# Transposed source one-hots built from a DRAM copy of the low byte of the sorted list, broadcast to all partitions, in place of PE transposes

A Trainium2 kernel in raw Bass, reviewed for correctness before it was run.

## The reference

~~~python
import numpy as np
import jax
import jax.numpy as jnp
def _softmax(x, axis=-1):
    return jax.nn.softmax(x, axis=axis)
def _gelu(x):
    return jax.nn.gelu(x, approximate=True)
def _silu(x):
    return jax.nn.silu(x)
def _sigmoid(x):
    return jax.nn.sigmoid(x)
def _layernorm(x, axis=-1, eps=1e-05):
    m = jnp.mean(x, axis=axis, keepdims=True)
    v = jnp.var(x, axis=axis, keepdims=True)
    return (x - m) / jnp.sqrt(v + eps)
def _scatter_add(tgt, idx, src, axis=0):
    return tgt.at[idx].add(src)
def _segment_sum(src, seg, n):
    return jax.ops.segment_sum(src, seg, n)
kernel_name = 'mk_gnn_resnorm_d1_gnn_r8_3e2c7a'
def setup_inputs(seed: int=0):
    np.random.seed(seed)
    _w = jnp.asarray
    def _rec_inputs():
        import jax
        import jax.numpy as jnp
        _gk = jax.random.key(seed)
        x = -0.000202 + 1 * jax.random.normal(jax.random.fold_in(_gk, 1), (12500, 128), jnp.float32)
        _s = jax.random.randint(jax.random.fold_in(_gk, 2), (200000,), 0, 12500, jnp.int32)
        _d = jax.random.randint(jax.random.fold_in(_gk, 3), (200000,), 0, 12500, jnp.int32)
        _loop = jnp.arange(12500, dtype=jnp.int32)
        src = jnp.concatenate([_s, _d, _loop])
        dst = jnp.concatenate([_d, _s, _loop])
        _o = jnp.argsort(dst, stable=True)
        src = src[_o]
        dst = dst[_o]
        return (x, src, dst)
    x, src, dst = _rec_inputs()
    def _L0_gnn_setup():
        import jax, jax.numpy as jnp
        import numpy as np
        N_NODES = 6250
        N_EDGES = 100000
        DIM = 128
        ATTN_DIM = 64
        key = jax.random.key(seed)
        ks = jax.random.split(key, 8)
        X = jax.random.normal(ks[0], (N_NODES, DIM), dtype=jnp.float32)
        edge_index = jax.random.randint(ks[1], (2, N_EDGES), 0, N_NODES, dtype=jnp.int64)
        s = 1.0 / np.sqrt(DIM)
        sa = 1.0 / np.sqrt(ATTN_DIM)
        Wq = jax.random.uniform(ks[2], (DIM, ATTN_DIM), jnp.float32, -s, s)
        Wk = jax.random.uniform(ks[3], (DIM, ATTN_DIM), jnp.float32, -s, s)
        Wphi = jax.random.uniform(ks[4], (ATTN_DIM,), jnp.float32, -sa, sa)
        Wy_w = jax.random.uniform(ks[5], (DIM, DIM), jnp.float32, -s, s)
        Wy_b = jax.random.uniform(ks[6], (DIM,), jnp.float32, -s, s)
        We = jax.random.uniform(ks[7], (ATTN_DIM, DIM), jnp.float32, -sa, sa)
        return {'X': X, 'edge_index': edge_index, 'Wq': Wq, 'Wk': Wk, 'Wphi': Wphi, 'Wy_w': Wy_w, 'Wy_b': Wy_b, 'We': We}
    _L0_gnn_all = _L0_gnn_setup()
    _L0_gnn_in = {k: v for k, v in _L0_gnn_all.items() if k in ('Wq', 'Wk', 'Wphi', 'Wy_w', 'Wy_b', 'We')}
    del _L0_gnn_all
    return {'x': x, 'src': src, 'dst': dst, 'L0_gnn_Wq': _L0_gnn_in['Wq'], 'L0_gnn_Wk': _L0_gnn_in['Wk'], 'L0_gnn_Wphi': _L0_gnn_in['Wphi'], 'L0_gnn_Wy_w': _L0_gnn_in['Wy_w'], 'L0_gnn_Wy_b': _L0_gnn_in['Wy_b'], 'L0_gnn_We': _L0_gnn_in['We']}
def reference(x, src, dst, L0_gnn_Wq, L0_gnn_Wk, L0_gnn_Wphi, L0_gnn_Wy_w, L0_gnn_Wy_b, L0_gnn_We):
    import jax
    import jax.numpy as jnp
    def _L0_gnn_ref(X, edge_index, Wq, Wk, Wphi, Wy_w, Wy_b, We):
        import jax, jax.numpy as jnp
        import numpy as np
        N_NODES = 6250
        N_EDGES = 100000
        DIM = 128
        ATTN_DIM = 64
        N = X.shape[0]
        src, dst = (edge_index[0], edge_index[1])
        q = (X @ Wq)[src]
        k = (X @ Wk)[dst]
        e = jnp.tanh(q + k)
        scores = e @ Wphi
        scores = scores - jnp.max(scores)
        exp_scores = jnp.exp(scores)
        denom = jax.ops.segment_sum(exp_scores, src, num_segments=N)
        alpha = exp_scores / (denom[src] + 1e-09)
        vy = (X @ Wy_w + Wy_b)[dst]
        ve = e @ We
        msg = alpha[:, None] * (vy + ve)
        out = jax.ops.segment_sum(msg, src, num_segments=N)
        return out
    edge_index = jnp.stack([src, dst])
    x = _layernorm(x + _L0_gnn_ref(x, edge_index, L0_gnn_Wq, L0_gnn_Wk, L0_gnn_Wphi, L0_gnn_Wy_w, L0_gnn_Wy_b, L0_gnn_We), axis=-1)
    return x
_drawn_inputs = setup_inputs
def setup_inputs(seed=0):
    import zlib
    import numpy as np
    out = dict(_drawn_inputs(seed))
    spreads = {}
    factors = {}
    for name, (base, spread) in spreads.items():
        noise = np.random.default_rng([zlib.crc32(name.encode()), seed]).standard_normal(out[name].shape)
        drawn = base * np.exp(spread * noise) if base else spread * noise
        out[name] = jnp.asarray(drawn.astype(out[name].dtype))
    for name, factor in factors.items():
        out[name] = (out[name] * factor).astype(out[name].dtype)
    return out
~~~

## The kernel before

This version passed the check below.

Parts that the change does not touch are left out, as marked.

~~~python
import concourse.bass as bass
from concourse import mybir
from contextlib import ExitStack
PARTS = 128
COLS = 64
UNIT = 4
PAIR = 2
UNITS_PER_PAIR = PAIR * PARTS // UNIT
UNITS_PER_ROW = COLS // UNIT
UNITS_PER_TILE = PARTS // UNIT
CHUNK = 16
PAIRS_PER_CHUNK = CHUNK // PAIR
LOOSE_BOUND = 30.0
FAR = 65536.0
SKIP = float(1 << 21)
ENGINES = ("sync", "gpsimd", "vector", "scalar", "tensor")
class Line:
    def __init__(self, engine, sem):
        self.engine, self.sem, self.n = engine, sem, 0
    def after(self):
        if self.n:
            self.engine.wait_ge(self.sem, self.n)
# ... lines 23 to 25 left out
def gnn_program(nc, x, src, dst, Wq, Wk, Wphi, Wy_w, Wy_b, We, out):
    f32, i32, u32 = mybir.dt.float32, mybir.dt.int32, mybir.dt.uint32
    bf16, f16 = mybir.dt.bfloat16, mybir.dt.float16
    ALU, ACT, AX = mybir.AluOpType, mybir.ActivationFunctionType, mybir.AxisListType
    N, D = x.shape
    E = src.shape[0]
    A = Wq.shape[1]
    NB = -(-N // PARTS)
    LAST = N - (NB - 1) * PARTS
    NT = -(-E // PARTS)
    EW = E // PARTS
    EREST = E - EW * PARTS
    ROW = A + D
    SUMS = D + A + 1
    SLOT = ROW + A + 1
    TPG = min(NT, PARTS * COLS // PARTS, (PARTS * COLS - NB * (UNIT - 1)) // PARTS)
    NG = -(-NT // TPG)
    g_tiles = [min(TPG, NT - g * TPG) for g in range(NG)]
    max_units = (E + NG * NB * (UNIT - 1)) // UNIT
    max_pairs = (max_units + NB * (UNITS_PER_PAIR - 1)) // UNITS_PER_PAIR
    NP = -(-max_pairs // PAIRS_PER_CHUNK) * PAIRS_PER_CHUNK
    NTS = NP * PAIR
    LU = NTS * UNITS_PER_TILE
    MAPC = 16
    assert NP <= PARTS * MAPC and N + 1 < 1 << 14 and NB * (UNIT - 1) < PARTS * COLS // 2
    NBL = 8
    NBH = -(-NB // NBL)
    assert TPG * NBL <= 512
    PB = 512 // NB
    GB = 4
    NE = NB + 1
    UPG = PARTS * UNITS_PER_ROW
    NQ = -(-NB // GB)
    XR = 4
    TX = 4
    MANY = 1 << 20
    NHC = -(-TPG // CHUNK)
    UNIT_BITS, UPP_BITS = UNIT.bit_length() - 1, UNITS_PER_PAIR.bit_length() - 1
    assert UNIT == 1 << UNIT_BITS and UNITS_PER_PAIR == 1 << UPP_BITS
    table = nc.dram_tensor("table", (N + 1, ROW), f32).ap()
    slist = nc.dram_tensor("sorted_list", (LU, UNIT), i32).ap()
    ctx = ExitStack()
    def sb(where, name, shape, dt):
        return where.enter_context(nc.sbuf_tensor(name, shape, dt))
    def sem(name):
        return ctx.enter_context(nc.semaphore(name))
    with ctx:
        bank = [ctx.enter_context(nc.psum_tensor(f"bank{i}", [PARTS, 512], f32)) for i in range(8)]
        row1 = sb(ctx, "row_1_to_128", [PARTS, PARTS], f32)
        part = sb(ctx, "partition_number", [PARTS, 1], f32)
        row1c = sb(ctx, "row_1_to_128_chunk", [PARTS, PARTS, CHUNK], bf16)
        identf = sb(ctx, "identity_f32", [PARTS, PARTS], f32)
        identb = sb(ctx, "identity_bf16", [PARTS, PARTS], bf16)
        before = sb(ctx, "before", [PARTS, PARTS], bf16)
        before_far = sb(ctx, "before_far", [PARTS, PARTS], bf16)
# ... lines 81 to 87 left out
        BOUND, NSHIFT, RMAX, GMAX, EPS9, TMP = (stat[:, i:i + 1] for i in range(6))
        passes = sb(ctx, "passes", [1, 1], i32)
        used = sb(ctx, "pairs_used", [1, 1], i32)
        q3 = sb(ctx, "q_parts", [PARTS, NB * 3 * A], bf16)
        bmap = sb(ctx, "pair_blocks", [PARTS, 2, MAPC], i32)
        q3v = q3[:, :].rearrange("p (b s f) -> p b s f", s=3, f=A)
        fences = {k: sem(f"fence_{k}") for k in ENGINES}
        def fence(e, name, n):
            e.drain().then_inc(fences[name], 1)
            for other in ENGINES:
                if other != name:
                    e.wait_ge(fences[other], n)
        def spread(col, n, m):
            return col.rearrange("p (a m) -> p a m", a=1).to_broadcast([PARTS, n, m])
        sort, early = ExitStack(), ExitStack()
# ... lines 103 to 120 left out
        ZU = max(z for z in range(1, 65) if LU // PARTS % z == 0)
# ... lines 122 to 136 left out
        COUNT, TURNED = [bank[4], bank[5]], [bank[6], bank[7]]
        GPS = -(-NG // (NQ + XR + 2))
        STEPS = max(-(-(NG + 3) // GPS), NQ + XR + 2)
# ... lines 140 to 147 left out
        def sync_early(e):
# ... lines 149 to 157 left out
            e.dma_start(web[A:A + 1, :], Wy_b.rearrange("(a n) -> a n", a=1)).then_inc(weights_loaded, 16)
            e.dma_start(phi[:, :], Wphi.rearrange("(a n) -> a n", a=1).to_broadcast([PARTS, A])).then_inc(weights_loaded, 16)
            e.wait_ge(row0_made, 1)
            e.dma_start(table[0:1, :], row0[:, :]).then_inc(row0_stored, 16)
# ... lines 162 to 176 left out
        def gpsimd_early(e):
            e.iota(row1[:, :], [[1, PARTS]], base=1, channel_multiplier=0, allow_small_or_imprecise_dtypes=True).then_inc(iotas_made, 1)
            e.iota(part[:, :], [[0, 1]], base=1, channel_multiplier=1, allow_small_or_imprecise_dtypes=True).then_inc(iotas_made, 1)
            e.iota(row1c[:, :, :], [[1, PARTS], [0, CHUNK]], base=1, channel_multiplier=0,
                   allow_small_or_imprecise_dtypes=True).then_inc(iotas_made, 1)
# ... lines 182 to 186 left out
        ALL_EDGES = 16 * (4 if EREST else 2)
        def vector_early(e, line):
# ... lines 189 to 202 left out
            line.after()
            e.tensor_scalar(passes[:, :], BOUND[0:1, :], LOOSE_BOUND, 1.0, ALU.is_ge, ALU.add).then_inc(consts_made, 1)
            line.did(e.memset(row0[:, :], 0.0))
            line.after()
            line.did(e.tensor_scalar(row0[:, 0:A], phi[0:1, :], 0.0, 60.0, ALU.is_lt, ALU.mult))
            line.after()
            e.tensor_scalar(row0[:, 0:A], row0[:, 0:A], -30.0, None, ALU.add).then_inc(row0_made, 1)
            S_, D_ = srcs[:, :], dsts[:, :]
            e.wait_ge(edges_loaded, ALL_EDGES)
# ... lines 212 to 226 left out
            e.wait_ge(rec_hi_int, 1)
            e.tensor_scalar(D_, D_, 2047, None, ALU.bitwise_and).then_inc(rec_lo_int, 1)
            if g_tiles[-1] < TPG:
                line.did(e.memset(counts[:, NG - 1, :], 0.0))
            for i in range(STEPS):
# ... lines 232 to 248 left out
                for g in groups_of(i, 0):
# ... lines 250 to 257 left out
                    e.tensor_tensor(hotl[:, g % 3, :, 0:T], spread(blk_lo[:, a:a + T], NBL, T), rowt[:, 0:NBL, 0:T],
                                    ALU.is_equal).then_inc(hots_made, 1)
        def scalar_early(e):
            def table_x(i):
                r0, r1 = N * i // TX, N * (i + 1) // TX
                e.dma_start(table[1 + r0:1 + r1, A:ROW], x[r0:r1, :]).then_inc(table_x_stored, 16)
            e.wait_ge(block_int, 1)
            e.activation(blk[:, :], tmp, ACT.Copy).then_inc(block_made, 1)
            e.wait_ge(high_int, 1)
            e.activation(blk_hi[:, :], high, ACT.Copy).then_inc(high_made, 1)
            e.wait_ge(edges_loaded, ALL_EDGES)
            e.activation(dsts[:, :], dsts[:, :], ACT.Copy, scale=256.0, bias=257.0).then_inc(dst_scaled, 1)
            e.wait_ge(rec_hi_int, 1)
            e.activation(rec_hi[:, :], tmp, ACT.Copy)
# ... lines 272 to 274 left out
            for i in range(STEPS):
                k = i - (XR - 1)
                if 0 <= k < NQ:
                    n = q_split(k)[1]
                    e.wait_ge(x_turned, k + 1)
                    if k >= 2:
                        e.wait_ge(kq_made, k - 1)
                    e.activation(xT[:, k % 2, 0:n * PARTS], bank[k % 2][:, 0:n * PARTS], ACT.Copy).then_inc(xT_made, 1)
                k = i - XR
                if 0 <= k < NQ:
# ... lines 285 to 287 left out
                    if k >= XR:
                        e.wait_ge(k_stored[k % XR], x_loads(k - XR))
                        e.wait_ge(rest_made, k - XR + 1)
                        e.wait_ge(q0_made, k - XR + 1)
                    e.activation(kst[:, k % XR, 0:n, :], kq, ACT.Copy).then_inc(kst_made, 1)
                    e.wait_ge(kst_made, k + 1)
                    for w0, w, r in [(0, whole, PARTS)] * (whole > 0) + [(whole, 1, LAST)] * (whole < n):
                        r0 = 1 + (b0 + w0) * PARTS
                        e.dma_start(table[r0:r0 + (w - 1) * PARTS + r, 0:A].rearrange("(b p) f -> p b f", p=r),
                                    kst[0:r, k % XR, w0:w0 + w, 0:A]).then_inc(k_stored[k % XR], 16)
                    e.activation(q3v[:, b0:b0 + n, 0, :], kst[:, k % XR, 0:n, A:2 * A], ACT.Copy).then_inc(q0_made, 1)
                k = i - (XR + 1)
                if 0 <= k < NQ:
                    b0, n, _ = q_split(k)
                    e.wait_ge(rest_made, k + 1)
                    e.activation(q3v[:, b0:b0 + n, 1, :], rest[:, k % 2, 0:n, :], ACT.Copy).then_inc(q1_made, 1)
                for j in range(i * GPS, (i + 1) * GPS):
                    g = j - 3
                    if 0 <= g < NG:
                        T = g_tiles[g]
# ... lines 308 to 310 left out
                        e.activation(counts[0:T, g, :].rearrange("t (h l) -> t h l", l=NBL),
                                     TURNED[g % 2][0:T, 0:NBL * NBH].rearrange("t (l h) -> t h l", h=NBH), ACT.Copy).then_inc(counts_out, 1)
                    g = j - 1
                    if 0 <= g < NG:
                        T = g_tiles[g]
                        e.wait_ge(tiles_counted, g + 1)
                        if g >= 2:
                            e.wait_ge(counts_turned, g - 1)
                        e.activation(tiles_of[:, g % 2, 0:T * NBL], COUNT[g % 2][0:NBH, 0:T * NBL], ACT.Copy).then_inc(tiles_out, 1)
                if 1 <= i <= TX:
                    table_x(i - 1)
                if i == 0:
                    e.wait_ge(zeros_made, 1)
                    e.dma_start(slist.rearrange("(p r a) u -> p r (a u)", p=PARTS, a=ZU),
                                spread(zeros[:, :], LU // PARTS // ZU, ZU * UNIT)).then_inc(list_zeroed, 16)
            for i in range(STEPS, TX + 1):
                table_x(i - 1)
            e.wait_ge(list_zeroed, 16)
        def tensor_early(e):
            e.wait_ge(consts_made, 1)
            for i in range(STEPS):
# ... lines 332 to 352 left out
                for j in range(i * GPS, (i + 1) * GPS):
                    g = j - 3
                    if 0 <= g < NG:
                        T = g_tiles[g]
# ... lines 357 to 364 left out
                    if 0 <= g < NG:
                        T, C = g_tiles[g], COUNT[g % 2]
# ... lines 367 to 395 left out
        TOTS, BASES = [bank[6], bank[0]], [bank[7], bank[1]]
        COLB, TOT, BASE = bank[4], bank[6], bank[7]
        GH = 512 // (2 * UNITS_PER_ROW)
        DEST = bank[0:4]
# ... lines 400 to 405 left out
        PLANS = [(n, g0, min(PB, NG - g0)) for n, g0 in enumerate(range(0, NG, PB))]
        cstart, cunit, cupto, cdelta, cstep = (colf[:, i, :] for i in range(5))
        def v3(ap, m):
            return ap[:, 0:m * NB].rearrange("p (g b) -> p g b", b=NB)
        def gpsimd_plan(e):
# ... lines 411 to 414 left out
        def scalar_plan(e):
            for n, g0, m in PLANS:
                k = n % 2
                e.wait_ge(totals_sum, n + 1)
                if n >= 2:
                    e.wait_ge(starts_made, n - 1)
                    e.wait_ge(units_out, n - 1)
                e.activation(toti[:, k, 0:m, :], v3(TOTS[k], m), ACT.Copy, bias=float(UNIT - 1)).then_inc(totals_out, 1)
                e.wait_ge(units_int, n + 1)
                e.activation(units[:, g0:g0 + m, :], toti[:, k, 0:m, :], ACT.Copy).then_inc(units_out, 1)
                e.wait_ge(base_split, n + 1)
                e.activation(base[0:TPG, :, g0:g0 + m, :], basei[0:TPG, k, 1:3, 0:m, :], ACT.Copy).then_inc(base_out, 1)
        def tensor_plan(e):
            for n, g0, m in PLANS:
# ... lines 429 to 455 left out
        def vector_plan(e, line):
            e.memset(starts[:, :, 0:1], 0.0).then_inc(starts_zeroed, 1)
            e.wait_ge(starts_zeroed, 1)
            for n, g0, m in PLANS:
# ... lines 460 to 470 left out
                e.scalar_tensor_tensor(basei[0:TPG, k, 0, 0:m, :], starts[0:TPG, g0:g0 + m, 0:NB], float(UNIT), v3(BASES[k][0:TPG, :], m),
                                       ALU.mult, ALU.add).then_inc(base_int_made, 1)
                e.wait_ge(base_int_made, n + 1)
                e.tensor_scalar(basei[0:TPG, k, 1, 0:m, :], basei[0:TPG, k, 0, 0:m, :], -PARTS, None, ALU.bitwise_and)
                e.tensor_scalar(basei[0:TPG, k, 2, 0:m, :], basei[0:TPG, k, 0, 0:m, :], PARTS - 1, None, ALU.bitwise_and).then_inc(base_split, 1)
            e.wait_ge(cols_turned, 1)
            line.did(e.tensor_copy(cstart[0:NE], COLB[0:NE, 0:NG]))
# ... lines 478 to 558 left out
        PLV, PLA = [bank[0], bank[1], bank[2], bank[7]], [bank[3], bank[4]]
        OUTP = [bank[5], bank[6]]
# ... lines 561 to 569 left out
        def batches(g, c):
            T = min(g_tiles[g], (c + 1) * CHUNK)
# ... lines 572 to 611 left out
        def vector_sort(e, line):
# ... lines 613 to 618 left out
            for what, g, c in sort_steps():
# ... lines 620 to 624 left out
                if what == "records":
# ... lines 626 to 628 left out
                    e.tensor_tensor(hotc[:, k, :, 0:m], spread(pcol[:, g % 2, cols], COLS, m), row1c[:, 0:COLS, 0:m],
                                    ALU.is_equal).then_inc(cols_made, 1)
                    e.tensor_tensor(hotr[:, k, :, 0:m], spread(prow[:, g % 2, cols], PARTS, m), row1c[:, :, 0:m], ALU.is_equal)
                    e.wait_ge(cols_made, n + 1)
# ... lines 633 to 643 left out
                elif what == "hot":
                    if g >= 2:
                        e.wait_ge(placed_for_vector, vector_batches_to(g - 2, c))
                    e.tensor_tensor(hot[:, g % 2, c, :, 0:m], spread(blk[:, a:a + m], NB, m), rowbc[:, :, 0:m], ALU.is_equal).then_inc(hots_ready, 1)
                elif what == "merge":
                    e.wait_ge(high_out, g + 1)
                    e.tensor_tensor(sortd[:, g, :], shi[:, :], OUTP[g % 2][:, COLS:2 * COLS], ALU.add).then_inc(group_merged, 1)
                elif what == "split":
                    T = g_tiles[g]
# ... lines 653 to 660 left out
                    line.did(e.tensor_scalar(prow[:, g % 2, 0:T], prc[:, 0, 0:T], 1.0, None, ALU.add))
                    e.tensor_scalar(pcol[:, g % 2, 0:T], prc[:, 1, 0:T], 1.0, None, ALU.add).then_inc(places_split, 1)
        def scalar_sort(e):
            e.wait_ge(near_made, 1)
            for what, g, c in sort_steps():
# ... lines 666 to 689 left out
                elif what == "add" and c == chunks_in(g) - 1:
                    e.wait_ge(records_added, n + 1)
                    if g >= 1:
                        e.wait_ge(group_merged, g)
                    e.activation(shi[:, :], OUTP[g % 2][:, 0:COLS], ACT.Copy, scale=2048.0).then_inc(high_out, 1)
        def tensor_sort(e):
            for what, g, c in sort_steps():
                n = chunk_no(g, c)
                k = n % 2
                if what == "place":
                    for t0, mt, by_scalar in batches(g, c):
                        if by_scalar:
                            b = scalar_batch[g, t0]
                            P = PLA[b % 2]
                            if b >= 2:
                                e.wait_ge(relus_done, relu_ends[b - 2][1])
                        else:
                            b = vector_batch[g, t0]
                            P = PLV[b % 4]
                            if b >= 4:
                                e.wait_ge(places_reduced, b - 3)
                        for t in range(t0, t0 + mt):
# ... lines 712 to 715 left out
                            e.wait_ge(hots_ready, n + 1)
                            made = e.matmul(o, before_far[:, :], hot[:, g % 2, c, :, t - c * CHUNK], start=False, stop=True)
                        made.then_inc(placed_for_scalar if by_scalar else placed_for_vector, 1)
                elif what == "add":
                    T, O = g_tiles[g], OUTP[g % 2]
                    e.wait_ge(high_records, n + 1)
                    e.wait_ge(low_records, n + 1)
                    if g >= 2:
                        e.wait_ge(group_merged, g - 1)
                    for t in range(min(CHUNK, T - c * CHUNK)):
                        made = e.matmul(O[:, 0:2 * COLS], hotr[:, k, :, t], recc[:, k, :, :, t], start=c + t == 0, stop=c * CHUNK + t == T - 1)
                    made.then_inc(records_added, 1)
        def gpsimd_sort(e):
            for g in range(NG):
                e.wait_ge(group_merged, g + 1)
                for j in range(UNITS_PER_ROW):
                    o = g * UNITS_PER_ROW + j
                    e.indirect_dma_start(slist, bass.IndirectOffsetOnAxis(ap=dest[:, o:o + 1].bitcast(u32), axis=0),
                                         sortd[:, g, j * UNIT:(j + 1) * UNIT], None, bounds_check=LU - 1, oob_is_err=False).then_inc(units_moved, 16)
            e.wait_ge(units_moved, 16 * UNITS_PER_ROW * NG)
        late.close()
        sort.close()
        main = ExitStack()
        sums = sb(main, "block_sums", [PARTS, NB * SUMS], f32)
        lists = ExitStack()
        gidx = sb(lists, "dst_rows", [PARTS, NTS], i32)
        lo = sb(lists, "src_in_block", [PARTS, NTS], bf16)
        lof = sb(lists, "src_in_block_f32", [PARTS, NTS], f32)
        score = sb(lists, "scores", [PARTS, NTS], f32)
        RING = 6
        slot = sb(lists, "gathered", [PARTS, RING, PAIR, SLOT], f32)
        oh = sb(lists, "src_onehots", [PARTS, 2, PARTS, CHUNK], bf16)
        ohT = sb(lists, "src_onehots_T", [PARTS, 3, PAIR * PARTS], bf16)
        ohw = sb(lists, "weighted_onehots", [PARTS, 3, PAIR, PARTS], f32)
        ephi = sb(lists, "e_times_phi", [PARTS, 2, PAIR, A], f32)
        wexp = sb(lists, "edge_weight", [PARTS, 4, PAIR], f32)
        rows_sb = sums[:, 0:-(-NTS // PARTS) * PARTS]
        vi = score[:, :].bitcast(i32)
        NR = -(-NTS // PARTS)
        rw, rrest = NTS // PARTS, NTS % PARTS
        half = NR // 2 * PARTS
        LB = [bank[4], bank[5], bank[6], bank[7]]
        LOADS = list(range(0, NR, 4))
        rows_cleared, list_loaded = sem("rows_cleared"), sem("list_loaded")
        rows_float_vector, rows_float_scalar = sem("rows_float_vector"), sem("rows_float_scalar")
        list_turned, list_out_vector, list_out_scalar, low_kept = sem("list_turned"), sem("list_out_vector"), sem("list_out_scalar"), sem("low_kept")
        def sync_lists(e):
            flat = slist.rearrange("(t a) u -> t (a u)", a=UNITS_PER_TILE)
            if rrest:
                e.wait_ge(rows_cleared, 1)
                e.dma_start(rows_sb[0:rrest, rw * PARTS:NR * PARTS].bitcast(i32), flat[rw * PARTS:NTS, :]).then_inc(list_loaded, 16)
            if rw:
                e.dma_start(rows_sb[:, 0:rw * PARTS].rearrange("p (k e) -> p k e", e=PARTS).bitcast(i32),
                            flat[0:rw * PARTS, :].rearrange("(k p) e -> p k e", p=PARTS)).then_inc(list_loaded, 16)
            e.wait_ge(row0_stored, 16)
        LIST_DMAS = 16 * ((rrest > 0) + (rw > 0))
        def list_width(i):
            return min(min(4, NR - i) * PARTS, NTS - i * PARTS)
        def vector_lists(e, line):
            if rrest:
                e.memset(rows_sb[:, rw * PARTS:NR * PARTS], 0.0).then_inc(rows_cleared, 1)
            e.wait_ge(list_loaded, LIST_DMAS)
            e.tensor_copy(rows_sb[:, half:], rows_sb[:, half:].bitcast(i32)).then_inc(rows_float_vector, 1)
            for n, i in enumerate(LOADS):
                if n % 2 == 0:
                    w = list_width(i)
                    e.wait_ge(list_turned, n + 1)
                    e.tensor_copy(vi[:, i * PARTS:i * PARTS + w], LB[n % 4][:, 0:w]).then_inc(list_out_vector, 1)
            e.wait_ge(list_out_vector, (len(LOADS) + 1) // 2)
            e.wait_ge(list_out_scalar, len(LOADS) // 2)
            line.did(e.tensor_scalar(gidx[:, :], vi, 8, None, ALU.logical_shift_right))
            line.after()
            e.tensor_scalar(vi, vi, 255, None, ALU.bitwise_and).then_inc(low_kept, 1)
            e.wait_ge(low_kept, 1)
            line.did(e.tensor_copy(lo[:, :], vi))
            line.did(e.memset(slot[:, :, :, SLOT - 1:SLOT], 1.0))
        def scalar_lists(e):
            e.wait_ge(list_loaded, LIST_DMAS)
            if half:
                e.activation(rows_sb[:, 0:half], rows_sb[:, 0:half].bitcast(i32), ACT.Copy).then_inc(rows_float_scalar, 1)
            for n, i in enumerate(LOADS):
                if n % 2:
                    w = list_width(i)
                    e.wait_ge(list_turned, n + 1)
                    e.activation(vi[:, i * PARTS:i * PARTS + w], LB[n % 4][:, 0:w], ACT.Copy).then_inc(list_out_scalar, 1)
            e.wait_ge(low_kept, 1)
            e.activation(lof[:, :], vi, ACT.Copy)
            e.wait_ge(table_x_stored, 16 * TX)
        def tensor_lists(e):
            e.wait_ge(rows_float_vector, 1)
            if half:
                e.wait_ge(rows_float_scalar, 1)
            for n, i in enumerate(LOADS):
                if n >= 4:
                    if n % 2:
                        e.wait_ge(list_out_scalar, n // 2 - 1)
                    else:
                        e.wait_ge(list_out_vector, n // 2 - 1)
                for j in range(min(4, NR - i)):
                    made = e.transpose(LB[n % 4][:, j * PARTS:(j + 1) * PARTS], rows_sb[:, (i + j) * PARTS:(i + j + 1) * PARTS], identf[:, :])
                made.then_inc(list_turned, 1)
        gathered = [sem(f"gathered_{i}") for i in range(RING)]
        sums_cleared_vector, sums_cleared_pool, onehots_made = sem("sums_cleared_vector"), sem("sums_cleared_pool"), sem("src_onehots_made")
        turned, turned_out, added_qk, tanh_made = sem("turned"), sem("turned_out"), sem("added_qk"), sem("tanh_made")
        times_phi, scored, weights_made, weighted = sem("times_phi"), sem("scored"), sem("weights_made"), sem("weighted")
        totalled, accumulated = sem("totalled"), sem("accumulated")
        row_max, core_max, shift_made, eps_made = sem("row_max"), sem("core_max"), sem("shift_made"), sem("eps_made")
        steps_over = {k: sem(f"steps_over_{k}") for k in ENGINES}
        arrive = {k: sem(f"pass_over_{k}") for k in ENGINES if k != "sync"}
        leave = {k: sem(f"pass_next_{k}") for k in ENGINES if k != "sync"}
        pass_sems = [*gathered, sums_cleared_vector, sums_cleared_pool, onehots_made, turned, turned_out, added_qk, tanh_made, times_phi, scored,
                     weights_made, weighted, totalled, accumulated, row_max, core_max, shift_made, eps_made, *steps_over.values()]
        QK, OT, SM = [bank[0], bank[1]], [bank[2], bank[3]], [bank[4], bank[5]]
        H3 = NB * SUMS // 3
        sure_pairs = -(-E // (PAIR * PARTS))
        NC = NP // PAIRS_PER_CHUNK
        FIRST_ASKED = min(NC, -(-sure_pairs // PAIRS_PER_CHUNK) + 1)
        TAIL = 6
        CUTS = [0, *(c * PAIRS_PER_CHUNK for c in range(FIRST_ASKED, NC + 1)), NP + TAIL]
        def block_registers(e, name):
            return [e.alloc_register(f"{name}{i}") for i in range(PAIRS_PER_CHUNK)]
        def load_blocks(e, regs, which, p):
            p_, c_ = p // MAPC, p % MAPC
            e.load(regs, bmap[p_:p_ + 1, which, c_:c_ + PAIRS_PER_CHUNK])
        def in_parts(e, part_of_pass, used_pairs, landed):
            part_of_pass(CUTS[0], CUTS[1])
            def more(i):
# ... lines 843 to 846 left out
                if i == len(CUTS) - 2:
                    part_of_pass(CUTS[i], CUTS[i + 1])
                    more(i + 1)
                    return
                with e.If(used_pairs > CUTS[i] - PAIRS_PER_CHUNK):
                    part_of_pass(CUTS[i], CUTS[i + 1])
                    more(i + 1)
                if landed:
                    with e.Else():
                        landed(CUTS[i])
            more(1)
        def gpsimd_steps(e, first, end):
            if first == 0:
                e.memset(sums[:, H3:2 * H3], 0.0).then_inc(sums_cleared_pool, 1)
            for p in range(first, min(end, NP)):
                r = p % RING
                if p >= RING:
                    e.wait_ge(totalled, p - RING + 1)
                for j in range(PAIR):
                    t = p * PAIR + j
                    e.indirect_dma_start(slot[:, r, j, 0:ROW], None, table,
                                         bass.IndirectOffsetOnAxis(ap=gidx[:, t:t + 1].bitcast(u32), axis=0)).then_inc(gathered[r], 16)
        def gpsimd_landed(e, end):
            for r in range(RING):
                uses = len(range(r, min(end, NP), RING))
                if uses:
                    e.wait_ge(gathered[r], 16 * PAIR * uses)
        def tensor_steps(e, regs, first, end):
            for step in range(first, end):
                p = step - 1
                if 0 <= p < NP:
                    c, k = p // PAIRS_PER_CHUNK, p // PAIRS_PER_CHUNK % 2
                    O = OT[p % 2][:, 0:PARTS].bitcast(bf16)
                    e.wait_ge(onehots_made, c + 1)
                    if p >= 2:
                        e.wait_ge(turned_out, p - 1)
                    for j in range(PAIR):
                        made = e.transpose(O[:, j * PARTS:(j + 1) * PARTS], oh[:, k, :, (p * PAIR + j) % CHUNK], identb[:, :])
                    made.then_inc(turned, 1)
                p = step - 2
                if 0 <= p < NP:
                    if p % PAIRS_PER_CHUNK == 0:
                        load_blocks(e, regs, 0, p)
                    K, r = QK[p % 2], p % RING
                    e.wait_ge(gathered[r], 16 * PAIR * (p // RING + 1))
                    if p >= 2:
                        e.wait_ge(tanh_made, p - 1)
                    e.matmul(K[:, 0:PAIR * A], identf[:, :], slot[:, r, :, 0:A], start=True, stop=False)
                    e.wait_ge(turned_out, p + 1)
                    for j in range(PAIR):
                        for s_ in range(3):
                            b = e.snap(regs[p % PAIRS_PER_CHUNK], min_val=0, max_val=(NB - 1) * 3 * A)
                            made = e.matmul(K[:, j * A:(j + 1) * A], ohT[:, p % 3, j * PARTS:(j + 1) * PARTS],
                                            q3[:, bass.ds(b + s_ * A, A)], start=False, stop=s_ == 2 and j == PAIR - 1)
                    made.then_inc(added_qk, 1)
                p = step - 5
                if 0 <= p < NP:
                    r = p % RING
                    e.wait_ge(weighted, p + 1)
                    if p >= 2:
                        e.wait_ge(accumulated, p - 1)
                    for j in range(PAIR):
                        made = e.matmul(SM[p % 2][:, 0:SUMS], ohw[:, p % 3, j, :], slot[:, r, j, A:SLOT], start=j == 0, stop=j == PAIR - 1)
                    made.then_inc(totalled, 1)
        def scalar_steps(e, first, end):
            for step in range(first, end):
                p = step - 1
                if 0 <= p < NP:
                    e.wait_ge(turned, p + 1)
                    if p >= 3:
                        e.wait_ge(added_qk, p - 2)
                    e.activation(ohT[:, p % 3, :], OT[p % 2][:, 0:PARTS].bitcast(bf16), ACT.Copy).then_inc(turned_out, 1)
                p = step - 2
                if 0 <= p < NP:
                    r = p % RING
                    e.wait_ge(added_qk, p + 1)
                    e.activation(slot[:, r, :, ROW:ROW + A], QK[p % 2][:, 0:PAIR * A].rearrange("p (j f) -> p j f", f=A),
                                 ACT.Tanh).then_inc(tanh_made, 1)
                p = step - 3
                if 0 <= p < NP:
                    e.wait_ge(scored, p + 1)
                    if p >= 4:
                        e.wait_ge(weighted, p - 3)
                    e.activation(wexp[:, p % 4, :], score[:, p * PAIR:(p + 1) * PAIR], ACT.Exp, bias=NSHIFT).then_inc(weights_made, 1)
        def vector_steps(e, regs, first, end):
            if first == 0:
                e.memset(sums[:, 0:H3], 0.0).then_inc(sums_cleared_vector, 1)
                e.memset(sums[:, 2 * H3:NB * SUMS], 0.0).then_inc(sums_cleared_vector, 1)
                if FIRST_ASKED < NC:
                    e.memset(score[:, (FIRST_ASKED - 1) * CHUNK:NTS], -1e30)
            for step in range(first, end):
                p = step
                if p < NP and p % PAIRS_PER_CHUNK == 0:
                    c = p // PAIRS_PER_CHUNK
                    if c >= 2:
                        e.wait_ge(turned, (c - 1) * PAIRS_PER_CHUNK)
                    e.tensor_tensor(oh[:, c % 2, :, :], spread(lo[:, c * CHUNK:(c + 1) * CHUNK], PARTS, CHUNK), row1c[:, :, :],
                                    ALU.is_equal).then_inc(onehots_made, 1)
                p = step - 3
                if 0 <= p < NP:
                    r, k = p % RING, p % 2
                    e.wait_ge(tanh_made, p + 1)
                    if p >= 2:
                        e.wait_ge(scored, p - 1)
                    e.tensor_tensor(ephi[:, k], slot[:, r, :, ROW:ROW + A], spread(phi[:, :], PAIR, A), ALU.mult).then_inc(times_phi, 1)
                    e.wait_ge(times_phi, p + 1)
                    e.tensor_reduce(score[:, p * PAIR:(p + 1) * PAIR], ephi[:, k], AX.X, ALU.add).then_inc(scored, 1)
                p = step - 6
                if 0 <= p < NP:
                    if p % PAIRS_PER_CHUNK == 0:
                        load_blocks(e, regs, 1, p)
                    b = e.snap(regs[p % PAIRS_PER_CHUNK], min_val=0, max_val=(NB - 1) * SUMS)
                    e.wait_ge(totalled, p + 1)
                    if p == 0:
                        e.wait_ge(sums_cleared_vector, 2)
                        e.wait_ge(sums_cleared_pool, 1)
                    else:
                        e.wait_ge(accumulated, p)
                    e.tensor_tensor(sums[:, bass.ds(b, SUMS)], sums[:, bass.ds(b, SUMS)], SM[p % 2][:, 0:SUMS], ALU.add).then_inc(accumulated, 1)
                p = step - 4
                if 0 <= p < NP:
                    e.wait_ge(weights_made, p + 1)
                    if p >= 3:
                        e.wait_ge(totalled, p - 2)
                    for j in range(PAIR):
                        t = p * PAIR + j
                        made = e.tensor_scalar(ohw[:, p % 3, j, :], row1[:, :], lof[:, t:t + 1], wexp[:, p % 4, j:j + 1], ALU.is_equal, ALU.mult)
# ... lines 974 to 991 left out
        FB = 2
        FX, FR = 4, 3
# ... lines 994 to 1007 left out
        TT, NUM = [bank[0], bank[1]], [bank[2], bank[3]]
        TE = A + 1
        NF = -(-NB // FB)
# ... lines 1011 to 1063 left out
        def scalar_final(e):
            for step in range(NF + 5):
                i = step - 2
                if 0 <= i < NF:
# ... lines 1068 to 1072 left out
                    e.activation(tT[:, s, 0:n, 0, :], ttv[:, :, 0, :], ACT.Copy)
                    e.activation(tT[0:TE, s, 0:n, 1, :], ttv[0:TE, :, 1, :], ACT.Copy).then_inc(sumsT_made, 1)
                i = step - 4
                if 0 <= i < NF:
# ... lines 1077 to 1082 left out
        def vector_final(e, line):
# ... lines 1084 to 1088 left out
            for step in range(NF + 5):
# ... lines 1090 to 1121 left out
                if 0 <= i < NF:
# ... lines 1123 to 1129 left out
                    made.then_inc(normed, 1)
                i = step - 4
                if 0 <= i < NF:
                    n, r = f_split(i)[1], i % FR
# ... lines 1134 to 1142 left out
        def _(e):
            sync_early(e)
            fence(e, "sync", 1)
            fence(e, "sync", 2)
            fence(e, "sync", 3)
            sync_lists(e)
            fence(e, "sync", 4)
            rounds, used_pairs = pass_count(e, "sync")
            with e.Fori(0, rounds):
                over(e, "sync")
                for s in arrive.values():
                    e.wait_ge(s, 1)
                for s in (*arrive.values(), *pass_sems):
                    e.sem_clear(s)
                for s in leave.values():
                    e.sem_inc(s, 1)
            sync_final(e)
        @block.gpsimd
        def _(e):
# ... lines 1162 to 1167 left out
            fence(e, "gpsimd", 4)
            rounds, used_pairs = pass_count(e, "gpsimd")
            with e.Fori(0, rounds):
                in_parts(e, lambda first, end: gpsimd_steps(e, first, end), used_pairs, lambda end: gpsimd_landed(e, end))
                over(e, "gpsimd")
                e.wait_ge(row_max, 1)
# ... lines 1174 to 1236 left out
_INS = ["x", "src", "dst", "L0_gnn_Wq", "L0_gnn_Wk", "L0_gnn_Wphi", "L0_gnn_Wy_w", "L0_gnn_Wy_b", "L0_gnn_We"]
def kernel(**inputs):
# ... lines 1239 to 1243 left out
    for name in _INS:
        a = np.ascontiguousarray(inputs[name])
        arrays[f"in_{name}"] = a
        args.append(nc.dram_tensor(f"in_{name}", a.shape, mybir.dt.from_np(a.dtype), kind="ExternalInput").ap())
    shape = arrays["in_x"].shape
    args.append(nc.dram_tensor("out", shape, mybir.dt.float32, kind="ExternalOutput").ap())
# ... lines 1250 to 1253 left out
~~~

## The change

The main loop needs, for each tile of 128 edges, a one-hot matrix with the source node on the partitions. The new version stores the low byte of the sorted list in DRAM as bf16 rows. For each chunk of 16 tiles, the sync queue broadcasts one 2048-element row to all partitions, and a single VectorE compare against the partition number makes the transposed one-hots. This removes the PE transposes, their PSUM banks and the ScalarE evacuation from the inner loop.

~~~diff
--- before.py
+++ after.py
@@ -63,8 +63,9 @@
     UNIT_BITS, UPP_BITS = UNIT.bit_length() - 1, UNITS_PER_PAIR.bit_length() - 1
     assert UNIT == 1 << UNIT_BITS and UNITS_PER_PAIR == 1 << UPP_BITS
     table = nc.dram_tensor("table", (N + 1, ROW), f32).ap()
     slist = nc.dram_tensor("sorted_list", (LU, UNIT), i32).ap()
+    lolist = nc.dram_tensor("src_in_block_list", (NTS, PARTS), bf16).ap()
     ctx = ExitStack()
     def sb(where, name, shape, dt):
         return where.enter_context(nc.sbuf_tensor(name, shape, dt))
     def sem(name):
@@ -738,19 +739,22 @@
         main = ExitStack()
         sums = sb(main, "block_sums", [PARTS, NB * SUMS], f32)
         lists = ExitStack()
         gidx = sb(lists, "dst_rows", [PARTS, NTS], i32)
-        lo = sb(lists, "src_in_block", [PARTS, NTS], bf16)
         lof = sb(lists, "src_in_block_f32", [PARTS, NTS], f32)
         score = sb(lists, "scores", [PARTS, NTS], f32)
         RING = 6
         slot = sb(lists, "gathered", [PARTS, RING, PAIR, SLOT], f32)
-        oh = sb(lists, "src_onehots", [PARTS, 2, PARTS, CHUNK], bf16)
-        ohT = sb(lists, "src_onehots_T", [PARTS, 3, PAIR * PARTS], bf16)
+        LOB = 3
+        lob = sb(lists, "src_in_block_rows", [PARTS, LOB, CHUNK * PARTS], bf16)
+        ohT = sb(lists, "src_onehots_T", [PARTS, 2, CHUNK * PARTS], bf16)
         ohw = sb(lists, "weighted_onehots", [PARTS, 3, PAIR, PARTS], f32)
         ephi = sb(lists, "e_times_phi", [PARTS, 2, PAIR, A], f32)
         wexp = sb(lists, "edge_weight", [PARTS, 4, PAIR], f32)
         rows_sb = sums[:, 0:-(-NTS // PARTS) * PARTS]
+        lows_i = sums[:, -(-NTS // PARTS) * PARTS:2 * -(-NTS // PARTS) * PARTS].bitcast(i32)
+        lows_b = sums[:, 2 * -(-NTS // PARTS) * PARTS:3 * -(-NTS // PARTS) * PARTS].bitcast(bf16)
+        part0 = sb(lists, "partition_number_from_0", [PARTS, 1], f32)
         vi = score[:, :].bitcast(i32)
         NR = -(-NTS // PARTS)
         rw, rrest = NTS // PARTS, NTS % PARTS
         half = NR // 2 * PARTS
@@ -758,8 +762,9 @@
         LOADS = list(range(0, NR, 4))
         rows_cleared, list_loaded = sem("rows_cleared"), sem("list_loaded")
         rows_float_vector, rows_float_scalar = sem("rows_float_vector"), sem("rows_float_scalar")
         list_turned, list_out_vector, list_out_scalar, low_kept = sem("list_turned"), sem("list_out_vector"), sem("list_out_scalar"), sem("low_kept")
+        lows_masked, lows_made, lows_stored = sem("lows_masked"), sem("lows_made"), sem("lows_stored")
         def sync_lists(e):
             flat = slist.rearrange("(t a) u -> t (a u)", a=UNITS_PER_TILE)
             if rrest:
                 e.wait_ge(rows_cleared, 1)
@@ -767,15 +772,24 @@
             if rw:
                 e.dma_start(rows_sb[:, 0:rw * PARTS].rearrange("p (k e) -> p k e", e=PARTS).bitcast(i32),
                             flat[0:rw * PARTS, :].rearrange("(k p) e -> p k e", p=PARTS)).then_inc(list_loaded, 16)
             e.wait_ge(row0_stored, 16)
+            e.wait_ge(lows_made, 1)
+            lv = lows_b[:, 0:NR * PARTS].rearrange("p (k e) -> p k e", e=PARTS)
+            if rw:
+                e.dma_start(lolist[0:rw * PARTS, :].rearrange("(k p) e -> p k e", p=PARTS), lv[:, 0:rw, :]).then_inc(lows_stored, 16)
+            if rrest:
+                e.dma_start(lolist[rw * PARTS:NTS, :], lv[0:rrest, rw, :]).then_inc(lows_stored, 16)
+            e.wait_ge(lows_stored, LIST_DMAS)
         LIST_DMAS = 16 * ((rrest > 0) + (rw > 0))
         def list_width(i):
             return min(min(4, NR - i) * PARTS, NTS - i * PARTS)
         def vector_lists(e, line):
             if rrest:
                 e.memset(rows_sb[:, rw * PARTS:NR * PARTS], 0.0).then_inc(rows_cleared, 1)
             e.wait_ge(list_loaded, LIST_DMAS)
+            e.tensor_scalar(lows_i, rows_sb.bitcast(i32), 255, None, ALU.bitwise_and).then_inc(lows_masked, 1)
+            e.wait_ge(lows_masked, 1)
             e.tensor_copy(rows_sb[:, half:], rows_sb[:, half:].bitcast(i32)).then_inc(rows_float_vector, 1)
             for n, i in enumerate(LOADS):
                 if n % 2 == 0:
                     w = list_width(i)
@@ -786,19 +800,21 @@
             line.did(e.tensor_scalar(gidx[:, :], vi, 8, None, ALU.logical_shift_right))
             line.after()
             e.tensor_scalar(vi, vi, 255, None, ALU.bitwise_and).then_inc(low_kept, 1)
             e.wait_ge(low_kept, 1)
-            line.did(e.tensor_copy(lo[:, :], vi))
+            line.did(e.tensor_scalar(part0[:, :], part[:, :], 0.0, None, ALU.add))
             line.did(e.memset(slot[:, :, :, SLOT - 1:SLOT], 1.0))
         def scalar_lists(e):
             e.wait_ge(list_loaded, LIST_DMAS)
+            e.wait_ge(lows_masked, 1)
             if half:
                 e.activation(rows_sb[:, 0:half], rows_sb[:, 0:half].bitcast(i32), ACT.Copy).then_inc(rows_float_scalar, 1)
             for n, i in enumerate(LOADS):
                 if n % 2:
                     w = list_width(i)
                     e.wait_ge(list_turned, n + 1)
                     e.activation(vi[:, i * PARTS:i * PARTS + w], LB[n % 4][:, 0:w], ACT.Copy).then_inc(list_out_scalar, 1)
+            e.activation(lows_b[:, 0:NR * PARTS], lows_i, ACT.Copy).then_inc(lows_made, 1)
             e.wait_ge(low_kept, 1)
             e.activation(lof[:, :], vi, ACT.Copy)
             e.wait_ge(table_x_stored, 16 * TX)
         def tensor_lists(e):
@@ -815,18 +831,19 @@
                     made = e.transpose(LB[n % 4][:, j * PARTS:(j + 1) * PARTS], rows_sb[:, (i + j) * PARTS:(i + j + 1) * PARTS], identf[:, :])
                 made.then_inc(list_turned, 1)
         gathered = [sem(f"gathered_{i}") for i in range(RING)]
         sums_cleared_vector, sums_cleared_pool, onehots_made = sem("sums_cleared_vector"), sem("sums_cleared_pool"), sem("src_onehots_made")
-        turned, turned_out, added_qk, tanh_made = sem("turned"), sem("turned_out"), sem("added_qk"), sem("tanh_made")
+        lows_loaded = [sem(f"src_in_block_rows_loaded_{i}") for i in range(LOB)]
+        added_qk, tanh_made = sem("added_qk"), sem("tanh_made")
         times_phi, scored, weights_made, weighted = sem("times_phi"), sem("scored"), sem("weights_made"), sem("weighted")
         totalled, accumulated = sem("totalled"), sem("accumulated")
         row_max, core_max, shift_made, eps_made = sem("row_max"), sem("core_max"), sem("shift_made"), sem("eps_made")
         steps_over = {k: sem(f"steps_over_{k}") for k in ENGINES}
         arrive = {k: sem(f"pass_over_{k}") for k in ENGINES if k != "sync"}
         leave = {k: sem(f"pass_next_{k}") for k in ENGINES if k != "sync"}
-        pass_sems = [*gathered, sums_cleared_vector, sums_cleared_pool, onehots_made, turned, turned_out, added_qk, tanh_made, times_phi, scored,
+        pass_sems = [*gathered, sums_cleared_vector, sums_cleared_pool, onehots_made, *lows_loaded, added_qk, tanh_made, times_phi, scored,
                      weights_made, weighted, totalled, accumulated, row_max, core_max, shift_made, eps_made, *steps_over.values()]
-        QK, OT, SM = [bank[0], bank[1]], [bank[2], bank[3]], [bank[4], bank[5]]
+        QK, SM = [bank[0], bank[1]], [bank[4], bank[5]]
         H3 = NB * SUMS // 3
         sure_pairs = -(-E // (PAIR * PARTS))
         NC = NP // PAIRS_PER_CHUNK
         FIRST_ASKED = min(NC, -(-sure_pairs // PAIRS_PER_CHUNK) + 1)
@@ -854,8 +871,15 @@
                 if landed:
                     with e.Else():
                         landed(CUTS[i])
             more(1)
+        def sync_steps(e, first, end):
+            for p in range(first, min(end, NP), PAIRS_PER_CHUNK):
+                c = p // PAIRS_PER_CHUNK
+                if c >= LOB:
+                    e.wait_ge(onehots_made, c - LOB + 1)
+                e.dma_start(lob[:, c % LOB, :], lolist[c * CHUNK:(c + 1) * CHUNK, :].rearrange("(a t) e -> a (t e)", a=1)
+                            .to_broadcast([PARTS, CHUNK * PARTS])).then_inc(lows_loaded[c % LOB], 16)
         def gpsimd_steps(e, first, end):
             if first == 0:
                 e.memset(sums[:, H3:2 * H3], 0.0).then_inc(sums_cleared_pool, 1)
             for p in range(first, min(end, NP)):
@@ -872,18 +896,8 @@
                 if uses:
                     e.wait_ge(gathered[r], 16 * PAIR * uses)
         def tensor_steps(e, regs, first, end):
             for step in range(first, end):
-                p = step - 1
-                if 0 <= p < NP:
-                    c, k = p // PAIRS_PER_CHUNK, p // PAIRS_PER_CHUNK % 2
-                    O = OT[p % 2][:, 0:PARTS].bitcast(bf16)
-                    e.wait_ge(onehots_made, c + 1)
-                    if p >= 2:
-                        e.wait_ge(turned_out, p - 1)
-                    for j in range(PAIR):
-                        made = e.transpose(O[:, j * PARTS:(j + 1) * PARTS], oh[:, k, :, (p * PAIR + j) % CHUNK], identb[:, :])
-                    made.then_inc(turned, 1)
                 p = step - 2
                 if 0 <= p < NP:
                     if p % PAIRS_PER_CHUNK == 0:
                         load_blocks(e, regs, 0, p)
@@ -891,13 +905,15 @@
                     e.wait_ge(gathered[r], 16 * PAIR * (p // RING + 1))
                     if p >= 2:
                         e.wait_ge(tanh_made, p - 1)
                     e.matmul(K[:, 0:PAIR * A], identf[:, :], slot[:, r, :, 0:A], start=True, stop=False)
-                    e.wait_ge(turned_out, p + 1)
+                    c = p // PAIRS_PER_CHUNK
+                    e.wait_ge(onehots_made, c + 1)
                     for j in range(PAIR):
+                        o = (p * PAIR + j) % CHUNK * PARTS
                         for s_ in range(3):
                             b = e.snap(regs[p % PAIRS_PER_CHUNK], min_val=0, max_val=(NB - 1) * 3 * A)
-                            made = e.matmul(K[:, j * A:(j + 1) * A], ohT[:, p % 3, j * PARTS:(j + 1) * PARTS],
+                            made = e.matmul(K[:, j * A:(j + 1) * A], ohT[:, c % 2, o:o + PARTS],
                                             q3[:, bass.ds(b + s_ * A, A)], start=False, stop=s_ == 2 and j == PAIR - 1)
                     made.then_inc(added_qk, 1)
                 p = step - 5
                 if 0 <= p < NP:
@@ -909,14 +925,8 @@
                         made = e.matmul(SM[p % 2][:, 0:SUMS], ohw[:, p % 3, j, :], slot[:, r, j, A:SLOT], start=j == 0, stop=j == PAIR - 1)
                     made.then_inc(totalled, 1)
         def scalar_steps(e, first, end):
             for step in range(first, end):
-                p = step - 1
-                if 0 <= p < NP:
-                    e.wait_ge(turned, p + 1)
-                    if p >= 3:
-                        e.wait_ge(added_qk, p - 2)
-                    e.activation(ohT[:, p % 3, :], OT[p % 2][:, 0:PARTS].bitcast(bf16), ACT.Copy).then_inc(turned_out, 1)
                 p = step - 2
                 if 0 <= p < NP:
                     r = p % RING
                     e.wait_ge(added_qk, p + 1)
@@ -937,12 +947,12 @@
             for step in range(first, end):
                 p = step
                 if p < NP and p % PAIRS_PER_CHUNK == 0:
                     c = p // PAIRS_PER_CHUNK
+                    e.wait_ge(lows_loaded[c % LOB], 16 * (c // LOB + 1))
                     if c >= 2:
-                        e.wait_ge(turned, (c - 1) * PAIRS_PER_CHUNK)
-                    e.tensor_tensor(oh[:, c % 2, :, :], spread(lo[:, c * CHUNK:(c + 1) * CHUNK], PARTS, CHUNK), row1c[:, :, :],
-                                    ALU.is_equal).then_inc(onehots_made, 1)
+                        e.wait_ge(added_qk, (c - 1) * PAIRS_PER_CHUNK)
+                    e.tensor_scalar(ohT[:, c % 2, :], lob[:, c % LOB, :], part0[:, :], None, ALU.is_equal).then_inc(onehots_made, 1)
                 p = step - 3
                 if 0 <= p < NP:
                     r, k = p % RING, p % 2
                     e.wait_ge(tanh_made, p + 1)
@@ -1148,8 +1158,9 @@
             sync_lists(e)
             fence(e, "sync", 4)
             rounds, used_pairs = pass_count(e, "sync")
             with e.Fori(0, rounds):
+                in_parts(e, lambda first, end: sync_steps(e, first, end), used_pairs, None)
                 over(e, "sync")
                 for s in arrive.values():
                     e.wait_ge(s, 1)
                 for s in (*arrive.values(), *pass_sems):
~~~

## The check

The check is the build for the chip, then a run in the instruction-level simulator with its race detector on. The run must end, and the outputs must be finite and agree with the reference within bounds. The ways it can end:

A. it passes
B. a data race: two accesses to the same memory (SBUF, PSUM or DRAM) that nothing orders, a PSUM bank conflict among them
C. a semaphore race: a wait that different increments can meet, or an increment or clear that is not ordered with a wait and can change what the wait sees
D. deadlock or hang: instructions wait on each other for ever, whether the build finds the cycle, the simulator stops, or the run times out
E. NaN or inf turns up in an output or on the way
F. wrong values: finite, but they differ from the reference by more than the check allows
G. a read of memory that was never written or still holds another tile's data, or an access out of bounds
H. the build refuses the kernel: no space, an operand or instruction that the hardware rules do not allow, or a check of the builder such as low-precision accumulation
I. the chip stops the program with an error

## The review, before the run

Sizes: N=12500, E=412500, NB=98, NP=1768 pairs, NTS=3536 tiles, NC=221 chunks, NR=28, rw=27, rrest=80.

**Values and layout.** Records carry `bias=257.0`, so the low byte is the source in its block plus 1, and 0 for padding. `ohw` compares the same byte with `row1` (1 to 128). `part` is an iota with `base=1, channel_multiplier=1`, so `part0 = part + 0.0` is p+1. The tensor's name says "from 0", but p+1 is the value needed. Byte 0 matches no partition, as before. bf16 holds 0 to 255 exactly.

List row k*128+p sits in partition p, columns k*128 onward. `lolist` is written back with the same `(k p) e -> p k e` view, plus 80 rest rows, so all 3536 rows are written. Tile i of a chunk is at `lob[..., i*128:]`, which matches `o = (p * PAIR + j) % CHUNK * PARTS`. `ohT` is [node, edge], the stationary layout used before.

**Scratch inside `sums`.** Rows take columns 0–3583, `lows_i` 3584–7167 and `lows_b` 7168–10751 of 18914, with no overlap. The mask reads `rows_sb` after `list_loaded` reaches 32; the last column block was cleared first. Both in-place conversions wait on `lows_masked`. ScalarE writes `lows_b` after that wait, and sync stores it after `lows_made`. The later memsets of `sums` are behind fence 4, which sync reaches only after `e.wait_ge(lows_stored, LIST_DMAS)`, both stores at 32. That wait also orders the stores before the `lolist` reads.

**`lob`, three slots.** The load of chunk c waits for `onehots_made >= c-2`, so the compare of chunk c-3 has finished reading. The compare waits for `16 * (c // LOB + 1)` on the semaphore of its slot. The next load on that semaphore is issued only after that compare, so no two loads in flight share a count.

**`ohT`, two slots.** Chunk c overwrites chunk c-2 after `added_qk >= (c-1)*8`, which covers all pairs through chunk c-2. The matmuls wait for `onehots_made >= c+1`.

**Deadlock.** At step 8c VectorE needs pairs up to 8c-9 added. Before it adds pair 8c-9, TensorE needs totals only up to pair 8c-13, whose weights VectorE made at step 8c-9. Gathers for that pair need totals older still. Sync waits only on older compares. No cycle.

**Partial passes.** `CUTS` is 0, 1624, 1632, …, 1768, 1774. Every `first` in `sync_steps` is a multiple of 8 and the tail range is empty. Sync and VectorE take the same branches, so each load issued is awaited by VectorE before the pass ends. No landing branch is needed. Sync clears `lows_loaded` after the arrivals; the semaphores are in `pass_sems`. The removed `turned` and `turned_out` are gone from that list.

**Lost transitive order.** Reuse of `slot` still runs through `totalled`, `gathered` and `added_qk`; reuse of QK through `tanh_made`. Neither needed the transposes. Banks 2 and 3 are simply idle in the steps.

**Build rules.** The f32 pointer scalar with `is_equal`, the int32 to bf16 ScalarE copy and the zero-stride DRAM broadcast all follow forms already in the kernel. SBUF grows by 20484 − 16800 bytes, about 3.7 KB. `sums`, the list tiles, `q3` and the visible constants come to about 199 KB (decimal), against about 213 KB usable by the Trainium skill's SBUF page. Semaphores grow by four.

**Least trust.** Three things are only partly visible: the SBUF total with the unseen constants, `pass_count` giving sync a usable `used_pairs`, and no unseen line changing `part`. The existing unpacking on sync and the persistent allocation of `part` support the last two. About 14 KB of room remains for the first.

Chances: A 84, B 3, C 2, D 2, E 1, F 3, G 1, H 4, I 0.

Forecast: A

## The result

The version passed the check. It also gave the right result on a Trainium2 chip.

## An earlier try

An earlier version of this change failed with a data race:

~~~text
RaceCondition: Single-core race (core 0)
WRITE(block_sums) without proper synchronization with prior op READ(block_sums) which is DVE instruction #2174, but this WRITE is only synchronized with DVE instructions through #2173.
Prior Instruction I-20955 : DVE TensorScalarPtr wait:S[list_loaded]>=32 out=[dt.int32@block_sums_set+3584:[[18914, 128], [1, 3584]]] in=[dt.int32@block_sums_set:[[18914, 128], [1, 3584]], 255] op0=AluOpType.bitwise_and reverse0=False op1=AluOpType.bypass reverse1=False apply_transpose=False is_tensor_scalar_addr=False is_scalar_tensor_tensor=False is_tensor_tensor_scan=False negate_second_output=False  update:S[lows_masked]++1
Current Instruction I-20956 : DVE TensorCopy out=[dt.float32@block_sums_set+1792:[[18914, 128], [1, 1792]]] in=[dt.int32@block_sums_set+1792:[[18914, 128], [1, 1792]]]  update:S[rows_float_vector]++1
~~~

From that version to this one:

~~~diff
--- before.py
+++ after.py
@@ -782,18 +782,19 @@
             e.wait_ge(lows_stored, LIST_DMAS)
         LIST_DMAS = 16 * ((rrest > 0) + (rw > 0))
         def list_width(i):
             return min(min(4, NR - i) * PARTS, NTS - i * PARTS)
         def vector_lists(e, line):
             if rrest:
                 e.memset(rows_sb[:, rw * PARTS:NR * PARTS], 0.0).then_inc(rows_cleared, 1)
             e.wait_ge(list_loaded, LIST_DMAS)
             e.tensor_scalar(lows_i, rows_sb.bitcast(i32), 255, None, ALU.bitwise_and).then_inc(lows_masked, 1)
+            e.wait_ge(lows_masked, 1)
             e.tensor_copy(rows_sb[:, half:], rows_sb[:, half:].bitcast(i32)).then_inc(rows_float_vector, 1)
             for n, i in enumerate(LOADS):
                 if n % 2 == 0:
                     w = list_width(i)
                     e.wait_ge(list_turned, n + 1)
                     e.tensor_copy(vi[:, i * PARTS:i * PARTS + w], LB[n % 4][:, 0:w]).then_inc(list_out_vector, 1)
             e.wait_ge(list_out_vector, (len(LOADS) + 1) // 2)
             e.wait_ge(list_out_scalar, len(LOADS) // 2)
             line.did(e.tensor_scalar(gidx[:, :], vi, 8, None, ALU.logical_shift_right))
~~~

## Why

**The mask and the in-place conversion.** This is the one place that a run decides. `e.tensor_scalar(lows_i, rows_sb.bitcast(i32), 255, None, ALU.bitwise_and)` reads all 3584 columns of the integer rows. The next VectorE instruction, `e.tensor_copy(rows_sb[:, half:], rows_sb[:, half:].bitcast(i32))`, rewrites columns 1792 to 3583 of them as floats.

The earlier try had no wait between the two. The race detector refused it as a WRITE of `block_sums` against a prior READ by the DVE instruction just before. The only difference to this version is `e.wait_ge(lows_masked, 1)`, and with it the check passes. Program order on one engine did not count as completion.

ScalarE rewrites the other half, columns 0 to 1791. Its wait on `lows_masked` was already present in the earlier try, since the diff does not add it.

**From `sums` to DRAM and back.** The three scratch views take columns 0–3583, 3584–7167 and 7168–10751 of 18914, so they do not overlap. ScalarE fills `lows_b` and signals `lows_made`. Sync waits for that, stores, and waits for `e.wait_ge(lows_stored, LIST_DMAS)`, which is 32 for the two stores. Sync reaches fence 4 only after that, so the memsets that clear `sums` and the loads from `lolist` both come later. Without that last wait nothing in the shown code would hold either of them behind the stores (not run).

**`lob`, three slots.** The load of chunk c waits for `e.wait_ge(onehots_made, c - LOB + 1)`, so the compare of chunk c−3 has finished reading the slot. A bound one lower would let chunk 3 land while chunk 0 is being compared (not run). Each slot has its own semaphore, and the compare waits for `16 * (c // LOB + 1)`. The Trainium skill's page on DMA states that two DMAs in flight on one semaphore can meet each other's waits. Here the next load of a slot is issued only after the compare that consumed the last one.

**`ohT`, two slots.** The compare of chunk c overwrites chunk c−2 after `e.wait_ge(added_qk, (c - 1) * PAIRS_PER_CHUNK)`. That count covers pairs 0 to 8c−9, the last pair of chunk c−2. TensorE reads only after `e.wait_ge(onehots_made, c + 1)`.

**No cycle.** VectorE at step 8c waits for pair 8c−9 to be added. TensorE adds that pair at its step 8c−7. The last total it forms before that is pair 8c−13, at step 8c−8. VectorE weights that pair at its step 8c−9, which stands earlier in its own code.

**Numbers.** The records carry `bias=257.0`, so the low byte is the node's place in its block plus 1, and 0 for padding. `part` counts from 1, and `part0` adds 0.0, so partition p holds p+1. Subtracting 1, as the tensor's name suggests, would move the matches by one partition, leave byte 128 without one and let padding match partition 0 (not run). bf16 holds these bytes exactly. `ohT` has nodes on partitions and edges along the row, the stationary layout that the transposes used to give.

**What the evidence does not settle.** Only the missing VectorE wait was tried. The other slips rest on reading. No run tells whether a second pass was executed. In such a pass, the first loads into `lob` and the first compares into `ohT` carry no wait on the last readers of those slots and rely on the barrier between passes. Nothing shown measures speed.

## On a chip

The version gave the right result on a Trainium2 chip, so correctness on that run is not open; timing is. By the skill's SBUF page, a bf16 `tensor_scalar` in SBUF can run in a 2-port mode that blocks GpSimd from writing descriptors, so the new compare may delay the gathers that GpSimd issues; no timing was shown.

## The review in hindsight

The forecast was right. The deciding step is "Both in-place conversions wait on `lows_masked`". The VectorE wait closes exactly the pair that raced in the earlier try; the ScalarE wait was already there.

It passes over the VectorE wait as quickly as any other line. That wait looks redundant, since mask and copy stand next to each other on one engine, and the earlier try shows that it is the line the result hung on. "Least trust" went to the SBUF total, `pass_count` and `part` instead.

There is one real gap. `part0` is written on VectorE and later read on VectorE as a pointer scalar, the kind of same-engine read that the skill's VectorE page measured stale between two consecutive instructions without a semaphore. The review checked its value but did not say what orders it. The `fence` helper, which drains the engine and then waits for the others, is the answer. The reuse of `lob` and `ohT` in a second pass was likewise not named; the review says that the loads are awaited before the pass ends and that the semaphores are cleared.

The counts of semaphores, columns and bytes hold up.

## What to carry to other kernels

When a change adds a new reader of a buffer that the next instruction converts in place, look for a wait on the reader's completion, even when both run on the same engine; the race detector refused the pair without it. Check every engine that rewrites part of the buffer, not only the one that reads it. For a ring filled by DMA, give each slot its own semaphore, as the skill's DMA page advises, and work out with numbers which use of the slot the refill waits for.
